# A change to a kernel

A Trainium2 kernel in raw Bass. Each change is traced through the code before it is run; then its result is given, and at the end why.

## The inputs

From the reference program:

~~~python
kernel_name = 'mk_gnn_preln_d2_gnn_r8_7c408c'
~~~

The reference program's inputs, by name, type and shape:

~~~text
x: float32 [6250, 256]
src: int32 [200000]
dst: int32 [200000]
edge_attr_64: float32 [200000, 64]
edge_type_16: int32 [200000]
edge_weight1: float32 [200000, 1]
L0_gnn_Wq: float32 [256, 256]
L0_gnn_Wk: float32 [256, 256]
L0_gnn_Wv: float32 [256, 256]
L0_gnn_W1: float32 [64, 256]
L0_gnn_b1: float32 [256]
L0_gnn_W2: float32 [256, 8]
L0_gnn_b2: float32 [8]
L0_gnn_Wo: float32 [256, 256]
L0_gnn_bo: float32 [256]
L1_gnn_weight: float32 [16, 256, 256]
L1_gnn_gate_weight: float32 [16, 256, 1]
~~~

## The kernel

This version passes the check below. Parts that the changes do not touch are left out, as marked.

~~~python
from contextlib import ExitStack
import concourse.bass as bass
from concourse import mybir
F32 = mybir.dt.float32
BF16 = mybir.dt.bfloat16
I32 = mybir.dt.int32
ALU = mybir.AluOpType
ACT = mybir.ActivationFunctionType
AX = mybir.AxisListType
P = 128
N, E, D, H, FE, RELS = 6250, 200000, 256, 8, 64, 16
HD = D // H
HD1 = HD + 1
BLOCKS = -(-N // P)
NPAD = BLOCKS * P
LAST_ROWS = N - (BLOCKS - 1) * P
GE = 2 * P
GROUPS = 16 * BLOCKS
FULL_GROUPS = E // GE
TAIL = E - FULL_GROUPS * GE
EPAD = GROUPS * GE
U = 4
STEPS = GROUPS + BLOCKS - 1
ITERS = STEPS // U
CHUNKS = GROUPS // U
TSTEPS = STEPS + U
TCOLS = 2 * TSTEPS
GCOLS = 2 * GROUPS
PADNODE = NPAD - 1
BIG = 1.0e30
EPS = 1.0e-5
Q32 = P // U
R = 8
CH = STEPS // R
KV = D + H * HD1
PENS = 770
LINE = 44
LINES = 160
WIN = 16 * (2 + 1 + 2 + U)
assert STEPS % (2 * R) == 0 and GROUPS % U == 0 and GROUPS * GE >= E and PADNODE >= N
def wait(eng, sem, value):
    if isinstance(value, int) and value <= 0:
        return
    eng.wait_ge(sem, value)
def hold(eng, sem, value, passed):
    eng.wait_ge(sem, value)
    eng.sem_inc(passed, 1)
def build(nc, x, src, dst, edge_attr, edge_type, edge_weight, wq, wk, wv, w1, b1, w2, b2, wo, bo,
          rel_w, gate_w, out):
    kv_d = nc.dram_tensor("kv_d", [NPAD, KV], F32, kind="Internal").ap()
    dstrow_d = nc.dram_tensor("dstrow_d", [TSTEPS, 2 * P], BF16, kind="Internal").ap()
    pens_d = nc.dram_tensor("pens_d", [TSTEPS, PENS], BF16, kind="Internal").ap()
    line_d = nc.dram_tensor("line_d", [1, CH, LINES], F32, kind="Internal").ap()
    src_d = nc.dram_tensor("src_d", [P, TCOLS], I32, kind="Internal").ap()
# ... lines 55 to 61 stand in the diff
            return ctx.enter_context(nc.sbuf_tensor(name, shape, dt))
        t = {}
        t["dst"] = sb("t_dst", [P, TCOLS])
        t["steps"] = sb("t_steps", [P, TSTEPS], I32)
        t["block"] = t["steps"][0:1, :]
        t["groups"] = t["steps"][32:33, :]
        t["gbase"] = t["steps"][64:65, 0:CH]
        t["iota"] = sb("t_iota", [P, P])
        t["node"] = sb("t_node", [P, 1])
        t["ident"] = sb("t_ident", [P, P])
        t["eps"] = sb("t_eps", [P, 1])
        t["one"] = sb("t_one", [P, 1])
        edge_tables(nc, t, src, dst, edge_type, edge_weight, dstrow_d, pens_d, line_d, src_d, rel_d, norm_d, past_d)
        with ExitStack() as att_ctx:
            att = att_ctx.enter_context(nc.sbuf_tensor("att", [P, BLOCKS, H, HD1], F32, side="right"))
            with nc.sbuf_tensor("q", [P, BLOCKS, D], F32) as q:
                node_projections(nc, t, q, att, x, wq, wk, wv, kv_d)
                attend(nc, t, q, att, edge_attr, w1, b1, w2, b2, kv_d, mlp_d, dstrow_d, pens_d, line_d, src_d)
            with nc.sbuf_tensor("x1", [P, BLOCKS, D], F32) as x1:
                messages(nc, t, att, x1, x, wo, bo, rel_w, gate_w, msg_d)
                att_ctx.close()
                message_sums(nc, t, x1, msg_d, rel_d, norm_d, past_d, out)
def phase(nc):
    ctx = ExitStack()
    sems = []
    def clear():
        nc.clear_and_free_semaphores(sems)
        nc.all_engine_barrier()
    ctx.callback(clear)
    def sb(name, shape, dt=F32):
        return ctx.enter_context(nc.sbuf_tensor(name, shape, dt))
    def ps(name, shape, dt=F32):
        return ctx.enter_context(nc.psum_tensor(name, shape, dt))
    def sem(name, n=None):
        if n is None:
            sems.append(nc.alloc_semaphore(name))
            return sems[-1]
        return [sem(f"{name}{i}") for i in range(n)]
    return ctx, sb, ps, sem
def edge_tables(nc, t, src, dst, edge_type, edge_weight, dstrow_d, pens_d, line_d, src_d, rel_d, norm_d, past_d):
    ctx, sb, ps, sem = phase(nc)
    J = -(-GROUPS // P)
    FULL_J = FULL_GROUPS // P
    REST = FULL_GROUPS - FULL_J * P
    PADROWS = GROUPS - FULL_J * P
    with ctx:
# ... lines 108 to 146 left out
        turned = [ps(f"turned{i}", [P, 512]) for i in range(4)]
        count = [ps(f"count{i}", [P, 512]) for i in range(2)]
        joint = [ps(f"joint{i}", [P, 512]) for i in range(2)]
# ... lines 150 to 185 left out
        def _(sp):
# ... lines 187 to 203 left out
            with nc.allow_non_contiguous_dma(reason="784 numbers"):
                sp.dma_start(past_d[:, 0:FULL_J * P].rearrange("a (j p) -> (a p) j", p=P), past[:, 0:FULL_J]).then_inc(stored, 16)
                sp.dma_start(past_d[:, FULL_J * P:GROUPS].rearrange("a p -> p a"), past[0:PADROWS, FULL_J:FULL_J + 1]).then_inc(stored, 16)
# ... lines 207 to 234 left out
        def _(pe):
# ... lines 236 to 246 left out
            for n, (f, to, half, k) in enumerate(jobs):
                if n >= 4:
                    pe.wait_ge(turned_taken if n >= 8 else dst_taken, n - 7 if n >= 8 else n - 3)
                if n < STEP_JOBS:
                    for i, (j, a, b) in enumerate(spans(half, BLOCKS - 1)):
                        rows = P if j < FULL_J else PADROWS
                        last = nc.tensor.matmul(turned[n % 4][:, a - half * HS:b - half * HS], f[0:rows, j, k::2], pick[0:rows, j, a:b],
                                                start=(i == 0), stop=(b == half * HS + HS), skip_group_check=True)
# ... lines 255 to 262 left out
            def on_line(to, half, column, shift, first, last):
                parts = [(j, max(a, j * P + shift), b) for j, a, b in spans(half, BLOCKS - 1 + shift) if max(a, j * P + shift) < b]
                for i, (j, a, b) in enumerate(parts):
                    rows = P if j < FULL_J else PADROWS
                    done = nc.tensor.matmul(to[0:1, a - half * HS:b - half * HS], column[0:rows, j:j + 1], pick[0:rows, j, a - shift:b - shift],
                                            start=(first and i == 0), stop=(last and i == len(parts) - 1), skip_group_check=True)
# ... lines 269 to 284 left out
        def _(act):
            for n, (f, to, half, k) in enumerate(jobs):
# ... lines 287 to 289 left out
                a, b = (half * HS, half * HS + HS) if n < STEP_JOBS else (half * HG, min(half * HG + HG, GROUPS))
# ... lines 291 to 300 left out
        def _(dve):
# ... lines 302 to 333 left out
            for half in range(2):
# ... lines 335 to 339 left out
                nc.vector.tensor_scalar(t["gbase"][:, c0:c1], count[half][64:65, R * c0 - a:HS:R][:, 0:c1 - c0], float(GROUPS - R), None, ALU.min)
# ... lines 341 to 370 left out
            nc.vector.tensor_scalar(base[:, :, :], step_of(grpf, 0)[:, :, 0:1], float(GROUPS - R), None, ALU.min)
# ... lines 372 to 384 left out
def blocks_loop(eng, body, last=BLOCKS):
# ... lines 386 to 392 left out
def node_projections(nc, t, q, att, x, wq, wk, wv, kv_d):
    ctx, sb, ps, sem = phase(nc)
# ... lines 395 to 401 left out
    with ctx:
# ... lines 403 to 411 left out
        turned = [ps(f"xT{i}", [P, 512]) for i in range(2)]
        qq = [ps(f"qq{i}", [P, 512]) for i in range(3)]
        kv = [ps(f"kv{i}", [P, 512]) for i in range(3)]
# ... lines 415 to 436 left out
        def _(sp):
            def load(i):
# ... lines 439 to 441 left out
                rows = x[bass.ds(i * (B * P), full * P), :].rearrange("(j p) d -> p j d", p=P)
# ... lines 443 to 450 left out
            def stores(i):
                for j in range(B):
                    n = B * i + j
                    sp.wait_ge(kv_ready, n + 1)
                    sp.dma_start(kv_d[bass.ds(n * P, P), :], kvo[:, j, :]).then_inc(kv_stored[j], 16)
# ... lines 456 to 471 left out
        def _(dve):
# ... lines 473 to 490 left out
            def iteration(i, more):
                for j in range(B):
                    if more:
# ... lines 494 to 497 left out
                        elif j == 2:
# ... lines 499 to 501 left out
                        elif j == 3:
                            aggregate(i + 1, (3, 4, 5, 6))
                        elif j == 5:
# ... lines 505 to 507 left out
                        elif j == 6:
# ... lines 509 to 522 left out
        def _(act):
            def root(i):
                act.wait_ge(mv_ready, B * (i + 1))
                nc.scalar.activation(std[:, :, :], mv[:, :, 1:2], ACT.Sqrt, bias=t["eps"][:, 0:1]).then_inc(std_ready, 1)
            def take_turned(n, j):
                act.wait_ge(turned_ready, n + 1)
                wait(act, proj_ready, n + 1 - BACK[j])
                nc.scalar.activation(hT[:, SLOT[j], :, :], turned[TURN[j]][:, 0:2 * P].rearrange("p (c n) -> p c n", c=2),
                                     ACT.Relu).then_inc(hT_ready, 1)
            def iteration(i, more):
                for j in range(B):
# ... lines 534 to 540 left out
                    nc.scalar.activation(q[:, bass.ds(n, 1), :].rearrange("p a d -> p (a d)"), qq[s][:, 0:D], ACT.Copy,
# ... lines 542 to 549 left out
            take_turned(0, 0)
            batches(act, iteration)
        @block.tensor
        def _(pe):
            def turn(n, j):
                pe.wait_ge(xn_ready, n + 1)
                wait(pe, hT_ready, n + 1 - TURN_BACK[j])
                for c in range(2):
                    last = nc.tensor.transpose(turned[TURN[j]][:, c * P:(c + 1) * P], xn[:, j, c * P:(c + 1) * P], t["ident"][:, :])
                last.then_inc(turned_ready, 1)
            def iteration(i, more):
                for j in range(B):
                    n = B * i + j
                    s = SLOT[j]
                    if j < B - 1 or more:
                        turn(n + 1, (j + 1) % B)
                    pe.wait_ge(hT_ready, n + 1)
                    wait(pe, kv_ready, n + 1 - BACK[j])
                    for c in range(2):
                        nc.tensor.matmul(qq[s][:, 0:D], hT[:, s, c, :], w[:, c, 0:D], start=(c == 0), stop=(c == 1))
                    for c in range(2):
                        last = nc.tensor.matmul(kv[s][:, :], hT[:, s, c, :], w[:, c, D:3 * D], start=(c == 0), stop=(c == 1))
                    last.then_inc(proj_ready, 1)
            pe.wait_ge(w_in, 48)
            turn(0, 0)
            batches(pe, iteration)
IN_RANGE = "counted on the chip: s - BLOCKS < group(s) <= s and below GROUPS, block(s) = s - group(s)"
def block_of(nc, eng, t, s):
    return nc.values_load(t["block"][0:1, bass.ds(s, 1)], engines=(eng.engine,), min_val=0, max_val=BLOCKS - 1,
                          skip_runtime_bounds_check_because=IN_RANGE)
IN_RANGE = "counted on the chip: s - BLOCKS < group(s) <= s and below GROUPS, block(s) = s - group(s)"
def block_of(nc, eng, t, s):
    return nc.values_load(t["block"][:, bass.ds(s, 1)], engines=(eng.engine,), min_val=0, max_val=BLOCKS - 1,
                          skip_runtime_bounds_check_because=IN_RANGE)
SLOTS = 2 * R
LATE = R + 3
PICKS = 4
HOTS2 = 2
PASSES = STEPS // SLOTS
def attend(nc, t, q, att, edge_attr, w1, b1, w2, b2, kv_d, mlp_d, dstrow_d, pens_d, line_d, src_d):
    ctx, sb, ps, sem = phase(nc)
    RH = R * H
    with ctx:
        w1s = sb("w1s", [P, D])
        w2s = sb("w2s", [P, 2, Q32])
        b1s = sb("b1s", [P, 2])
# ... lines 596 to 603 stand in the diff
        far_dst = sb("far_dst", [P, 2, P])
        onehot = sb("onehot", [P, HOTS2, 2, P])
        idx = sb("idx", [P, 2, 2 * R], I32)
# ... lines 607 to 613 stand in the diff
        less_head = sb("less_head", [RH, R, H])
        place = sb("place", [RH, R, H])
        firstmax = sb("firstmax", [1, H, R])
        fwd = sb("fwd", [RH, GE])
        top = sb("top", [RH, GE])
        lastmax = sb("lastmax", [1, H, R + 1])
        carried = sb("carried", [1, H, R + 1])
        onward = sb("onward", [1, H, R])
        before = sb("before", [1, RH])
        after = sb("after", [1, RH])
        newmax = sb("newmax", [1, H])
        fall = sb("fall", [1, H])
        first_node = sb("first_node", [1, P])
# ... lines 627 to 633 stand in the diff
        p_soft = ps("p_soft", [P, 512])
        p_score = p_soft[0:RH, 0:GE]
        p_back = p_soft[:, GE:GE + 2 * RH]
        p_line = p_soft[0:1, GE + 2 * RH:GE + 4 * RH]
        p_ends = p_soft[0:RH, GE + 2 * RH:GE + 2 * RH + 2]
        p_scale = p_soft[:, GE + 2 * RH + H:GE + 2 * RH + 2 * H]
        w_in = sem("w1_in")
        w2_cleared = sem("w2_cleared")
        cleared = sem("at_cleared")
# ... lines 643 to 650 stand in the diff
        dsts_in = sem("dsts_in", 2)
        idx_in = sem("kv_idx_in", 2)
        emlp_in = sem("emlp_in")
        pens_in = sem("pens_in")
        line_in = sem("line_in")
        shift_in = sem("shift_in")
        place_ready = sem("place_ready")
        gathered = sem("kv_in", SLOTS)
        far_ready = sem("far_ready")
        pick_ready = sem("pickT_ready")
        fard_ready = sem("fard_ready")
        hot_ready = sem("hot_ready")
        q_done = sem("q_done")
        prod_done = sem("prod_done")
        dots_done = sem("dots_done")
        score_done = sem("score_done")
        fwd_done = sem("fwd_done")
        top_done = sem("top_done")
        line_up = sem("line_up")
        link = sem("line_link")
        line_done = sem("line_done")
        line_down = sem("line_down")
        ends_link = sem("ends_link")
        drop_done = sem("drop_done")
        drop_turned = sem("drop_turned")
        scale_ready = sem("scale_ready")
        wgt_ready = sem("wgt_ready")
        weighed = sem("weighed")
        summed = sem("summed")
        added = sem("added")
        scaled = sem("scaled")
        pool_go = sem("at_pool_go")
        dve_go = sem("at_dve_go")
        pe_go = sem("at_pe_go")
        block = ctx.enter_context(nc.Block())
        acc = att[:, :, :, :].rearrange("p b h c -> p b (h c)")
        chunks = edge_attr[0:FULL_GROUPS * GE, :].rearrange("(g p k) f -> p g (k f)", p=P, k=2)
        def first(i):
            return isinstance(i, int) and i == 0
        def passes(eng, body):
            body(0)
            with eng.Fori(1, CHUNKS // 4 - 2) as i:
                body(i)
            for i in range(CHUNKS // 4 - 2, PASSES + 1):
                body(i)
        def is_step(s):
            return not isinstance(s, int) or 0 <= s < STEPS
        def is_chunk(c):
            return not isinstance(c, int) or 0 <= c < CH
        def is_quad(m):
            return not isinstance(m, int) or 0 <= m < CHUNKS
        @block.sync
        def _(sp):
            def load_dsts(i, pair):
                if not first(i):
                    sp.wait_ge(pick_ready, U * i + 2 * pair + 2 - U)
                two = dstrow_d[bass.ds(U * i + 2 * pair, 2), :].rearrange("(a s) e -> a (s e)", a=1)
                sp.dma_start(dsts[:, 2 * pair:2 * pair + 2, :].rearrange("p s e -> p (s e)"),
                             two.to_broadcast([P, 4 * P])).then_inc(dsts_in[pair], 16)
            def load_idx(c, half):
                if not (isinstance(c, int) and c < 2):
                    sp.wait_ge(prod_done, R * (c - 1))
                sp.dma_start(idx[:, half, :], src_d[:, bass.ds(2 * R * c, 2 * R)]).then_inc(idx_in[half], 16)
            def load_ef(m):
                if not first(m):
                    sp.wait_ge(ef_turned, m)
                if isinstance(m, int) and m == CHUNKS - 1:
                    g = U * m
                    sp.dma_start(raw[:, 0:FULL_GROUPS - g, :], chunks[:, g:FULL_GROUPS, :]).then_inc(ef_in, 16)
                    sp.dma_start(raw[0:TAIL // 2, FULL_GROUPS - g, :],
                                 edge_attr[FULL_GROUPS * GE:E, :].rearrange("(p k) f -> p (k f)", k=2)).then_inc(ef_in, 16)
                else:
# ... lines 723 to 729 stand in the diff
                    sp.wait_ge(score_done, c)
# ... lines 731 to 737 stand in the diff
                    sp.wait_ge(drop_done, c)
                sp.dma_start(pens[:, :], pens_d[bass.ds(R * c, R), :].unsqueeze(1).to_broadcast([R, H, PENS])).then_inc(pens_in, 16)
                sp.dma_start(line[:, :], line_d[:, bass.ds(c, 1), 0:LINES - R].rearrange("a c e -> a (c e)")).then_inc(line_in, 16)
            def body(i):
                for v in range(U):
                    m = U * i + v
                    if is_step(U * m + U):
                        load_dsts(m + 1, 0)
# ... lines 746 to 758 stand in the diff
            for k in range(2):
                sp.dma_start(w1s[k * FE:(k + 1) * FE, :], w1[:, :]).then_inc(w_in, 16)
            with nc.allow_non_contiguous_dma(reason="256 numbers"):
                sp.dma_start(b1s[:, :], b1.rearrange("(c p) -> p c", p=P)).then_inc(w_in, 16)
                sp.wait_ge(w2_cleared, 2)
                for half in range(2):
                    sp.dma_start(w2s[:, half, 0:Q32:Q32 // H], w2[half * P:(half + 1) * P, :]).then_inc(w_in, 16)
                for g in range(U):
# ... lines 767 to 774 stand in the diff
        def _(pool):
            def body(i):
                for u in range(SLOTS):
                    if not is_step(SLOTS * i + u):
                        return
                    half = u // R
                    if u % R == 0:
                        hold(pool, idx_in[half], 16 * (i + 1), pool_go)
                    if not first(i):
                        hold(pool, summed, SLOTS * i + u + 1 - SLOTS, pool_go)
                    for k in range(2):
                        c = 2 * (u % R) + k
                        pool.indirect_dma_start(rows[:, u, k, :], None, kv_d[:, :],
                                                bass.IndirectOffsetOnAxis(idx[:, half, c:c + 1], 0)).then_inc(gathered[u], 16)
            pool.memset(w2s[:, :, :], 0.0).then_inc(w2_cleared, 1)
            pool.memset(b2s[:, :], 0.0).then_inc(w2_cleared, 1)
            pool.memset(lastmax[:, :, 0:1], -BIG).then_inc(cleared, 1)
            pool.memset(after[:, :], -BIG).then_inc(cleared, 1)
            for h in range(H):
                pool.memset(less_head[:, :, h:h + 1], -float(h)).then_inc(cleared, 1)
            passes(pool, body)
        @block.scalar
        def _(act):
# ... lines 798 to 814 stand in the diff
                    act.wait_ge(dsts_in[u // 2], 16 * (n + 1))
                if not first(s):
                    act.wait_ge(pick_ready, s)
                nc.scalar.activation(far_node[:, :], dsts[:, u, :], ACT.Abs, scale=-1.0, bias=t["node"][:, 0:1]).then_inc(far_ready, 1)
            def pick(s, u):
                act.wait_ge(far_ready, s + 1)
                if not (isinstance(s, int) and s < PICKS):
                    act.wait_ge(q_done, s + 1 - PICKS)
                nc.scalar.activation(pickT[:, u, :], far_node[:, :], ACT.Relu, scale=-1.0,
                                     bias=t["one"][:, 0:1]).then_inc(pick_ready, 1)
            def measure_dst(s):
                if not first(s):
                    act.wait_ge(hot_ready, s)
                for k in range(2):
                    nc.scalar.activation(far_dst[:, k, :], t["iota"][:, :], ACT.Abs, scale=-1.0,
                                         bias=t["dst"][:, bass.ds(2 * s + k, 1)]).then_inc(fard_ready, 1)
            def hot(s, x):
                act.wait_ge(fard_ready, 2 * s + 2)
                if not (isinstance(s, int) and s < HOTS2):
                    act.wait_ge(summed, s + 1 - HOTS2)
                nc.scalar.activation(onehot[:, x, :, :], far_dst[:, :, :], ACT.Relu, scale=-1.0,
                                     bias=t["one"][:, 0:1]).then_inc(hot_ready, 1)
            def weights(c, x):
                act.wait_ge(drop_turned, c + 1)
                if not first(c):
                    act.wait_ge(scaled, c)
                nc.scalar.activation(scale[:, :], p_scale, ACT.Exp).then_inc(scale_ready, 1)
                if not (isinstance(c, int) and c < 2):
                    act.wait_ge(weighed, R * (c - 1))
                nc.scalar.activation(wgt[:, x, :, :, :].rearrange("p k r h -> p k (r h)"),
                                     p_back.rearrange("p (k e) -> p k e", k=2), ACT.Exp).then_inc(wgt_ready, 1)
            def body(i):
                for u in range(SLOTS):
                    s = SLOTS * i + u
                    m = U * i + u // U
                    c = 2 * i + u // R - 1
                    if is_step(s + 3):
# ... lines 852 to 864 stand in the diff
                        hot(s - LATE, (u - LATE) % HOTS2)
                    if u % R == 3 and is_chunk(c):
                        weights(c, (u // R - 1) % 2)
            for s in range(3):
                measure(s, s, 0)
# ... lines 870 to 904 stand in the diff
                pe.wait_ge(pick_ready, s + 1)
                if not (isinstance(s, int) and s < 2):
                    pe.wait_ge(prod_done, s - 1)
                for k in range(2):
                    last = nc.tensor.matmul(p_q[u % 2][:, k * D:(k + 1) * D], pickT[:, u % PICKS, k * P:(k + 1) * P],
# ... lines 910 to 916 stand in the diff
                    hold(pe, wgt_ready, c, pe_go)
# ... lines 918 to 925 stand in the diff
                nc.tensor.transpose(p_line[:, RH:2 * RH], top[:, GE - 1:GE], t["ident"][0:RH, 0:RH]).then_inc(line_up, 1)
            def down(c):
                hold(pe, line_done, c + 1, pe_go)
                nc.tensor.transpose(p_ends[:, 0:1], before[:, :], t["ident"][0:1, 0:1])
                nc.tensor.transpose(p_ends[:, 1:2], after[:, :], t["ident"][0:1, 0:1])
                nc.tensor.matmul(p_scale, first_node[:, :], fall[:, :], start=True, stop=True).then_inc(line_down, 1)
            def turn_drop(c):
                hold(pe, drop_done, c + 1, pe_go)
                for k in range(2):
                    last = nc.tensor.transpose(p_back[:, k * RH:(k + 1) * RH], fwd[:, k::2], t["ident"][0:RH, 0:RH])
                last.then_inc(drop_turned, 1)
            def add_up(s, u):
                pe.wait_ge(hot_ready, s + 1)
                pe.wait_ge(weighed, s + 1)
                if not (isinstance(s, int) and s < 2):
                    pe.wait_ge(added, s - 1)
                for k in range(2):
                    last = nc.tensor.matmul(sums[u % 2][:, 0:KV - D], onehot[:, u % HOTS2, k, :], rows[:, u % SLOTS, k, D:KV],
                                            start=(k == 0), stop=(k == 1))
                last.then_inc(summed, 1)
            def body(i):
                for u in range(SLOTS):
                    s = SLOTS * i + u
                    m = U * i + u // U
                    c = 2 * i + u // R - 1
                    if is_step(s + 1):
                        select(s + 1, u + 1)
                    if is_chunk(c) and u % R < 4:
                        if u % R == 0:
                            score(c, (u // R - 1) % 2)
                        elif u % R == 1:
                            up(c)
                        elif u % R == 2:
# ... lines 959 to 974 stand in the diff
            pe.wait_ge(w_in, WIN)
            turn_ef(0)
# ... lines 977 to 984 stand in the diff
            def dot(s, u, n, x):
                dve.wait_ge(q_done, s + 1)
                dve.wait_ge(gathered[u], 32 * (n + 1))
                if not first(s):
                    dve.wait_ge(dots_done, s)
                nc.vector.tensor_tensor(prod[:, :, :], p_q[u % 2][:, :].rearrange("p (k d) -> p k d", k=2), rows[:, u, :, 0:D],
                                        ALU.mult).then_inc(prod_done, 1)
                dve.wait_ge(prod_done, s + 1)
                if u % R == 0 and not (isinstance(s, int) and s < 2 * R):
                    dve.wait_ge(score_done, n * 2 + u // R - 1)
                nc.vector.tensor_reduce(dots[:, x, :, u % R, :], prod[:, :, :].rearrange("p k (h c) -> p k h c", h=H),
                                        AX.X, ALU.add).then_inc(dots_done, 1)
            def scans(c):
                hold(dve, score_done, c + 1, dve_go)
                hold(dve, pens_in, 16 * (c + 1), dve_go)
                if not first(c):
                    hold(dve, drop_turned, c, dve_go)
                nc.vector.tensor_tensor_scan(fwd[:, :], pens[:, 0:GE], p_score, -BIG, ALU.add, ALU.max).then_inc(fwd_done, 1)
                hold(dve, fwd_done, c + 1, dve_go)
                nc.vector.tensor_tensor_scan(top[:, ::-1], pens[:, 1:GE + 1][:, ::-1], fwd[:, ::-1], -BIG, ALU.add, ALU.max).then_inc(top_done, 1)
            LINKS = 9
            def chain(c, s0):
                def linked(n, scan=False):
                    if scan:
                        hold(dve, link, LINKS * c + n, dve_go)
                    else:
                        dve.wait_ge(link, LINKS * c + n)
                flat = lambda x: x[:, :, :].rearrange("a h r -> a (h r)")
                by_head = lambda x: x.rearrange("a (r h) -> a h r", h=H)
                pen = lambda x, w: line[:, x:x + w].unsqueeze(1).to_broadcast([1, H, w])
                hold(dve, line_in, 16 * (c + 1), dve_go)
                dve.wait_ge(line_up, c + 1)
                nc.vector.tensor_copy(lastmax[:, :, 1:R + 1], by_head(p_line[:, RH:2 * RH])).then_inc(link, 1)
                nc.vector.tensor_copy(firstmax[:, :, :], by_head(p_line[:, 0:RH])[:, :, ::-1]).then_inc(link, 1)
                nc.vector.tensor_scalar(first_node[:, :], t["iota"][0:1, :], t["dst"][0:1, bass.ds(2 * s0, 1)], None,
                                        ALU.is_equal).then_inc(link, 1)
                linked(1, True)
                nc.vector.tensor_tensor_scan(flat(carried), line[:, 0:H * (R + 1)], flat(lastmax), -BIG, ALU.add, ALU.max).then_inc(link, 1)
                linked(2, True)
                nc.vector.tensor_tensor_scan(flat(onward), line[:, H * (R + 1):H * (2 * R + 1)], flat(firstmax), -BIG, ALU.add, ALU.max).then_inc(link, 1)
                linked(4)
                nc.vector.tensor_tensor(by_head(before[:, :]), carried[:, :, 0:R], pen(136, R), ALU.add).then_inc(link, 1)
                nc.vector.tensor_copy(lastmax[:, :, 0:1], carried[:, :, R:R + 1]).then_inc(link, 1)
                linked(5)
                nc.vector.tensor_tensor(by_head(after[:, :])[:, :, 0:R - 1], onward[:, :, R - 2::-1], pen(144, R - 1),
                                        ALU.add).then_inc(link, 1)
# ... lines 1031 to 1034 left out
            def put(c):
                dve.wait_ge(shift_in, 16 * (c + 1))
                if not first(c):
                    dve.wait_ge(score_done, c)
                nc.vector.scalar_tensor_tensor(out=place[:, :, :], in0=shift[:, :].unsqueeze(2).to_broadcast([RH, R, H]),
                                               scalar=t["node"][0:RH, 0:1], in1=less_head[:, :, :], op0=ALU.subtract,
                                               op1=ALU.is_equal).then_inc(place_ready, 1)
            def drop(c):
# ... lines 1043 to 1051 left out
                nc.vector.tensor_tensor(fwd[:, :], p_score, top[:, :], ALU.subtract).then_inc(drop_done, 1)
# ... lines 1053 to 1057 left out
            def rescale(s, c):
                b = block_of(nc, dve, t, s)
                dve.wait_ge(scale_ready, c + 1)
                if not first(s):
                    dve.wait_ge(added, s)
                to = att[:, bass.ds(b, 1), :, :].rearrange("p b h c -> p (b h) c")
                nc.vector.tensor_tensor(to, to, scale[:, :].unsqueeze(2).to_broadcast([P, H, HD1]), ALU.mult).then_inc(scaled, 1)
            def add(s, u, c):
# ... lines 1066 to 1069 left out
                if not first(s):
                    dve.wait_ge(added, s)
                to = acc[:, bass.ds(b, 1), :]
                nc.vector.tensor_tensor(to, to, sums[u % 2][:, 0:KV - D].unsqueeze(1), ALU.add).then_inc(added, 1)
            def body(i):
                for u in range(SLOTS):
# ... lines 1076 to 1081 left out
                    if is_chunk(c) and u % R < 3:
                        if u % R == 0:
                            scans(c)
                        elif u % R == 1:
# ... lines 1086 to 1101 left out
GTURNS = GROUPS // RING
# ... lines 1103 to 1106 left out
assert STEPS % RING == 0 and GROUPS % RING == 0 and TSTEPS >= STEPS
def messages(nc, t, att, x1, x, wo, bo, rel_w, gate_w, msg_d):
    ctx, sb, ps, sem = phase(nc)
    QUARTERS = 4
    with ctx:
# ... lines 1112 to 1129 left out
        p_oT = ps("p_oT", [P, 512])
        p_o = ps("p_o", [P, 512])
        p_xT = ps("p_xT", [P, 512])
        p_g = ps("p_g", [P, 512])
        p_m = [ps(f"p_m{i}", [P, 512]) for i in range(4)]
# ... lines 1135 to 1170 left out
        def _(sp):
            def load(b, s, n, rows=P):
                wait(sp, x1_ready, b - 1)
                sp.dma_start(xin[0:rows, s, :], x[bass.ds(b * P, rows), :]).then_inc(x_in[s], 16)
            def store(b):
                for q in range(QUARTERS):
# ... lines 1177 to 1179 left out
                    sp.dma_start(table[bass.ds(b * P, P), 4 * q:4 * q + 4, :], msg[:, 4 * q:4 * q + 4, :]).then_inc(msg_stored[q], 16)
# ... lines 1181 to 1215 left out
        def _(dve):
            def normalise(b, s, n):
                a = att[:, bass.ds(b, 1), :, :].rearrange("p b h c -> p (b h) c")
# ... lines 1219 to 1223 left out
            def residual(b, s, n):
                to = x1[:, bass.ds(b, 1), :].rearrange("p b d -> p (b d)")
# ... lines 1226 to 1232 left out
            def layer_norm(b, s, n):
                to = x1[:, bass.ds(b, 1), :].rearrange("p b d -> p (b d)")
# ... lines 1235 to 1260 left out
        def _(act):
# ... lines 1262 to 1264 left out
            def root(b, s, n):
                act.wait_ge(ln_link, 3 * b + 2)
                nc.scalar.activation(std[:, :], mv[:, 1:2], ACT.Sqrt, bias=t["eps"][:, 0:1]).then_inc(std_ready, 1)
            def take_hT(b, s, n):
                act.wait_ge(xT_done, b + 1)
                nc.scalar.activation(hT[:, s, :, :], p_xT[:, 0:2 * P].rearrange("p (c n) -> p c n", c=2), ACT.Relu).then_inc(hT_ready, 1)
# ... lines 1271 to 1358 left out
def group_sums(nc, t, x1, msg_d, rel_d, norm_d, past_d, agg, out):
    ctx, sb, ps, sem = phase(nc)
    with ctx:
# ... lines 1362 to 1365 left out
        past = sb("m_past", [1, GROUPS], I32)
        sums = [ps(f"m_sums{i}", [P, 512]) for i in range(BANKS)]
# ... lines 1368 to 1387 left out
        def _(pool):
            def body(i):
                for u in range(RING):
# ... lines 1391 to 1394 left out
                    for k in range(2):
                        c = 2 * (u % 2) + k
                        pool.indirect_dma_start(rows[:, u, k, :], None, msg_d[:, :],
                                                bass.IndirectOffsetOnAxis(idx[:, u // 2, c:c + 1], 0)).then_inc(gathered[u], 16)
            turns(pool, body, GTURNS)
        @block.sync
        def _(sp):
            def free(g):
                done = nc.values_load(past[:, bass.ds(g, 1)], engines=(sp.engine,), min_val=1, max_val=STEPS,
                                      skip_runtime_bounds_check_because=IN_RANGE)
                hold(sp, summed, done & 1023, freed)
            def body(i):
                for v in range(PAIRS_IN_RING):
# ... lines 1408 to 1411 left out
                    sp.dma_start(idx[:, v, :], rel_d[:, bass.ds(2 * g, 4)]).then_inc(idx_in[v], 16)
# ... lines 1413 to 1415 left out
                    elif v == 0:
# ... lines 1417 to 1428 left out
        def _(act):
            def body(i):
                for u in range(RING):
                    g = RING * i + u
                    act.wait_ge(gathered[u], 32 * (i + 1))
                    for k in range(2):
                        last = nc.scalar.activation(rows[:, u, k, :], rows[:, u, k, :], ACT.Copy, scale=norm[:, bass.ds(2 * g + k, 1)])
# ... lines 1436 to 1439 left out
        def _(pe):
            def body(i):
                for u in range(RING):
                    s = RING * i + u
                    groups = nc.values_load(t["groups"][:, bass.ds(s, 1)], engines=(pe.engine,), min_val=1, max_val=GROUPS,
# ... lines 1445 to 1449 left out
                    for k in range(2):
                        last = nc.tensor.matmul(sums[u % BANKS][:, 0:D], onehot[:, u % HOTS, k, :],
                                                rows[:, bass.ds((groups + RING - 1) & (RING - 1), 1), k, :].rearrange("p a d -> p (a d)"),
# ... lines 1453 to 1456 left out
        def _(dve):
            def prepare(i, u):
# ... lines 1459 to 1461 left out
                nc.vector.tensor_tensor(onehot[:, u % HOTS, :, :], t["iota"][:, :].unsqueeze(1).to_broadcast([P, 2, P]),
                                        t["dst"][:, bass.ds(2 * s, 2)].unsqueeze(2).to_broadcast([P, 2, P]),
                                        ALU.is_equal).then_inc(onehot_ready, 1)
            def add(s, u):
# ... lines 1466 to 1469 left out
                to = agg[:, bass.ds(b, 1), :]
                nc.vector.tensor_tensor(to, to, sums[u % BANKS][:, 0:D].unsqueeze(1), ALU.add).then_inc(added, 1)
                if isinstance(s, int) and s >= GROUPS - 1:
                    leave(s - GROUPS + 1, s)
# ... lines 1474 to 1497 left out
def kernel(**inputs):
# ... lines 1499 to 1504 left out
    for name in _INS:
        a = _np.ascontiguousarray(inputs[name])
        arrays[f"in_{name}_dram"] = a
        args.append(nc.dram_tensor(f"in_{name}_dram", a.shape, _mybir.dt.from_np(a.dtype), kind="ExternalInput").ap())
    args.append(nc.dram_tensor("out_0_dram", (N, D), F32, kind="ExternalOutput").ap())
# ... lines 1510 to 1512 left out
~~~

## The check

Each version is built for the chip and then run in the instruction-level simulator with its race detector on. The run must end, and the outputs must be finite and agree with the reference within bounds. A version can fail by a data race, a semaphore race, a deadlock, NaN or inf, wrong values, a read of memory that it has not written, or a refusal by the build. The simulator fills memory that was never written with NaN and refuses most reads of bytes that still belong to an earlier tile.

## Change 1, to the kernel above

~~~diff
--- before.py
+++ after.py
@@ -55,7 +55,7 @@
     rel_d = nc.dram_tensor("rel_d", [P, GCOLS], I32, kind="Internal").ap()
     norm_d = nc.dram_tensor("norm_d", [P, GCOLS], F32, kind="Internal").ap()
     past_d = nc.dram_tensor("past_d", [1, GROUPS], I32, kind="Internal").ap()
-    mlp_d = nc.dram_tensor("mlp_d", [GROUPS * H, GE], F32, kind="Internal").ap()
+    mlp_d = nc.dram_tensor("mlp_d", [GROUPS * 2 * H, P], F32, kind="Internal").ap()
     msg_d = nc.dram_tensor("msg_d", [RELS * NPAD, D], F32, kind="Internal").ap()
     with ExitStack() as ctx:
         def sb(name, shape, dt=F32):
@@ -596,8 +596,8 @@
         b2s = sb("b2s", [P, 1])
         raw = sb("ef_raw", [P, U, P])
         efT = sb("efT", [P, U, P])
-        hid = sb("hid", [P, 2, U, P])
-        mlp = sb("mlp", [P, P, 2])
+        hid = sb("hid", [P, 2, 2, 2, P])
+        mlp = sb("mlp", [P, 2, P])
         dsts = sb("dsts", [P, U, 2 * P], BF16)
         far_node = sb("far_node", [P, 2 * P])
         pickT = sb("pickT", [P, PICKS, 2 * P])
@@ -607,7 +607,7 @@
         rows = sb("kv_rows", [P, SLOTS, 2, KV])
         prod = sb("prod", [P, 2, D])
         dots = sb("dots", [P, 2, 2, R, H])
-        emlp = sb("emlp", [RH, GE])
+        emlp = sb("emlp", [RH, 2, P])
         pens = sb("pens", [RH, PENS], BF16)
         line = sb("line", [1, LINES - R])
         shift = sb("shift", [RH, R])
@@ -627,7 +627,9 @@
         ends = sb("ends", [RH, 2])
         wgt = sb("wgt", [P, 2, 2, R, H])
         scale = sb("scale", [P, H])
-        p_hid = [ps(f"p_hid{i}", [P, 512]) for i in range(2)]
+        hid_banks = ps("p_hid", [P, 1024])
+        p_hid = [hid_banks[:, 0:512], hid_banks[:, 512:1024]]
+        both = hid_banks[:, :].rearrange("p (k e) -> p k e", k=2)
         p_mlp = ps("p_mlp", [P, 512])
         p_q = [ps(f"p_q{i}", [P, 512]) for i in range(2)]
         sums = [ps(f"sums{i}", [P, 512]) for i in range(2)]
@@ -643,8 +645,8 @@
         ef_in = sem("ef_in")
         ef_turned = sem("ef_turned")
         efT_ready = sem("efT_ready")
-        hid_done = sem("hid_done", 2)
-        hid_ready = sem("hid_ready", 2)
+        hid_done = sem("hid_done")
+        hid_ready = sem("hid_ready")
         mlp_done = sem("mlp_done")
         mlp_taken = sem("mlp_taken")
         mlp_stored = sem("mlp_stored")
@@ -723,7 +725,8 @@
                     sp.dma_start(raw[:, :, :], chunks[:, bass.ds(U * m, U), :]).then_inc(ef_in, 16)
             def store_mlp(m):
                 sp.wait_ge(mlp_taken, m + 1)
-                sp.dma_start(mlp_d[bass.ds(U * H * m, U * H), :], mlp[0:P:Q32 // H, :, :].rearrange("r p k -> r (p k)")).then_inc(mlp_stored, 16)
+                sp.dma_start(mlp_d[bass.ds(2 * U * H * m, 2 * U * H), :].rearrange("(j r) e -> r j e", j=2),
+                             mlp[0:P:Q32 // H, :, :]).then_inc(mlp_stored, 16)
             def load_chunk(c, quads):
                 sp.wait_ge(mlp_stored, 16 * quads)
                 if not first(c):
@@ -731,7 +734,9 @@
                     sp.wait_ge(place_ready, c)
                 g = nc.values_load(t["gbase"][:, bass.ds(c, 1)], engines=(sp.engine,), min_val=0, max_val=GROUPS - R,
                                    skip_runtime_bounds_check_because=IN_RANGE)
-                sp.dma_start(emlp[:, :], mlp_d[bass.ds(H * g, RH), :]).then_inc(emlp_in, 16)
+                rows_of = mlp_d[bass.ds(2 * H * g, 2 * RH), :].rearrange("(r k h) e -> k r h e", k=2, h=H)
+                for k in range(2):
+                    sp.dma_start(emlp[:, k, :], rows_of[k]).then_inc(emlp_in, 16)
                 sp.dma_start(shift[:, :], line_d[:, bass.ds(c, 1), LINES - R:LINES].rearrange("a c e -> (a c) e")
                              .to_broadcast([RH, R])).then_inc(shift_in, 16)
                 if not first(c):
@@ -746,13 +751,13 @@
                         load_dsts(m + 1, 1)
                     if v % 2 == 0 and is_chunk(2 * i + v // 2 + 1):
                         load_idx(2 * i + v // 2 + 1, (v // 2 + 1) % 2)
+                    if is_quad(m + 2):
+                        load_ef(m + 2)
+                    if is_quad(m):
+                        store_mlp(m)
                     if v % 2 == 1 and is_chunk(2 * i + v // 2):
                         quads = m + 1 if not isinstance(m, int) else min(m + 1, CHUNKS)
                         load_chunk(2 * i + v // 2, quads)
-                    if is_quad(m + 3):
-                        load_ef(m + 3)
-                    if is_quad(m + 1):
-                        store_mlp(m + 1)
             load_idx(0, 0)
             for pair in range(2):
                 load_dsts(0, pair)
@@ -767,8 +772,6 @@
                     sp.dma_start(b2s[g * Q32:(g + 1) * Q32:Q32 // H, :], b2.rearrange("(h a) -> h a", a=1)).then_inc(w_in, 16)
             load_ef(0)
             load_ef(1)
-            store_mlp(0)
-            load_ef(2)
             passes(sp, body)
             sp.wait_ge(mlp_stored, 16 * CHUNKS)
         @block.gpsimd
@@ -798,17 +801,16 @@
             def take_ef(m):
                 act.wait_ge(ef_turned, m + 1)
                 nc.scalar.activation(efT[:, :, :], p_hid[0][:, :].rearrange("p (g e) -> p g e", g=U), ACT.Copy).then_inc(efT_ready, 1)
-            def take_hidden(m, half):
-                act.wait_ge(hid_done[half], m + 1)
-                for k in range(2):
-                    nc.scalar.activation(hid[:, k, :, :], p_hid[k][:, :].rearrange("p (g e) -> p g e", g=U), ACT.Relu,
-                                         bias=b1s[:, half:half + 1]).then_inc(hid_ready[half], 1)
+            def take_hidden(pair):
+                act.wait_ge(hid_done, pair + 1)
+                for half in range(2):
+                    nc.scalar.activation(hid[:, half, :, :, :].rearrange("p k g e -> p k (g e)"), both[:, :, half * GE:(half + 1) * GE], ACT.Relu,
+                                         bias=b1s[:, half:half + 1]).then_inc(hid_ready, 1)
             def take_mlp(m):
                 act.wait_ge(mlp_done, m + 1)
                 if not first(m):
                     act.wait_ge(mlp_stored, 16 * m)
-                nc.scalar.activation(mlp[:, :, :].rearrange("r p k -> r k p"),
-                                     p_mlp[:, 0:2 * P].rearrange("r (k p) -> r k p", k=2),
+                nc.scalar.activation(mlp[:, :, :], p_mlp[:, 0:2 * P].rearrange("r (j p) -> r j p", j=2),
                                      ACT.Identity, bias=b2s[:, :]).then_inc(mlp_taken, 1)
             def measure(s, u, n):
                 if u % 2 == 0:
@@ -852,13 +854,12 @@
                         measure(s + 3, (u + 3) % U, m + (u % U + 3) // U)
                     if is_step(s - LATE):
                         measure_dst(s - LATE)
-                    if is_quad(m + 1):
-                        if u % U < 2:
-                            take_hidden(m + 1, u % U)
-                        elif u % U == 2:
-                            take_mlp(m + 1)
-                    if u % U == 3 and is_quad(m + 2):
-                        take_ef(m + 2)
+                    if u % U == 0 and is_quad(m + 1):
+                        take_ef(m + 1)
+                    if u % U == 1 and is_quad(m):
+                        take_mlp(m)
+                    if u % 2 == 1 and is_quad(m + 1):
+                        take_hidden(2 * (m + 1) + u % U // 2)
                     if is_step(s + 3):
                         pick(s + 3, (u + 3) % PICKS)
                     if is_step(s - LATE):
@@ -870,35 +871,40 @@
                 pick(s, s)
             act.wait_ge(w_in, WIN)
             take_ef(0)
-            take_hidden(0, 0)
-            take_hidden(0, 1)
-            take_mlp(0)
-            take_ef(1)
+            take_hidden(0)
+            take_hidden(1)
             passes(act, body)
         @block.tensor
         def _(pe):
             def turn_ef(m):
                 pe.wait_ge(ef_in, 16 * (m + 1) if not (isinstance(m, int) and m == CHUNKS - 1) else 16 * (CHUNKS + 1))
+                if not first(m):
+                    pe.wait_ge(hid_ready, 4 * m - 1)
                 for g in range(U):
                     last = nc.tensor.transpose(p_hid[0][:, g * P:(g + 1) * P], raw[:, g, :], t["ident"][:, :])
                 last.then_inc(ef_turned, 1)
-            def hidden(m, half):
-                if half == 0:
+            def hidden(m, j):
+                if j == 0:
                     pe.wait_ge(efT_ready, m + 1)
-                for k in range(2):
-                    last = nc.tensor.matmul(p_hid[k][:, :], w1s[k * FE:(k + 1) * FE, half * P:(half + 1) * P],
-                                            efT[k * FE:(k + 1) * FE, :, :], start=True, stop=True)
-                last.then_inc(hid_done[half], 1)
-            def mlp_out(m, half):
-                if half == 0 and not first(m):
+                if not (first(m) and j == 0):
+                    pe.wait_ge(hid_ready, 4 * m + 2 * j)
+                for half in range(2):
+                    for k in range(2):
+                        last = nc.tensor.matmul(p_hid[k][:, half * GE:(half + 1) * GE], w1s[k * FE:(k + 1) * FE, half * P:(half + 1) * P],
+                                                efT[k * FE:(k + 1) * FE, 2 * j:2 * j + 2, :], start=True, stop=True)
+                last.then_inc(hid_done, 1)
+            def mlp_out(m, j):
+                if j == 0 and not first(m):
                     pe.wait_ge(mlp_taken, m)
-                pe.wait_ge(hid_ready[half], 2 * m + 2)
-                for k in range(2):
-                    for g in range(U):
-                        last = nc.tensor.matmul(p_mlp[g * Q32:(g + 1) * Q32, k * P:(k + 1) * P], w2s[:, half, :],
-                                                hid[:, k, g, :], start=(half == 0 and k == 0), stop=(half == 1),
-                                                skip_group_check=True)
-                if half == 1:
+                pe.wait_ge(hid_ready, 4 * m + 2 * j + 2)
+                for half in range(2):
+                    for g in range(2):
+                        for k in range(2):
+                            c = 2 * g + k
+                            last = nc.tensor.matmul(p_mlp[c * Q32:(c + 1) * Q32, j * P:(j + 1) * P], w2s[:, half, :],
+                                                    hid[:, half, k, g, :], start=(half == 0), stop=(half == 1),
+                                                    skip_group_check=True)
+                if j == 1:
                     last.then_inc(mlp_done, 1)
             def select(s, u):
                 b = block_of(nc, pe, t, s)
@@ -910,7 +916,7 @@
                                             q[:, bass.ds(b, 1), :], start=True, stop=True)
                 last.then_inc(q_done, 1)
             def score(c, x):
-                pe.wait_ge(emlp_in, 16 * (c + 1))
+                pe.wait_ge(emlp_in, 32 * (c + 1))
                 hold(pe, place_ready, c + 1, pe_go)
                 hold(pe, dots_done, R * (c + 1), pe_go)
                 if not first(c):
@@ -918,8 +924,10 @@
                 for k in range(2):
                     nc.tensor.matmul(p_score[:, k::2], dots[:, x, k, :, :].rearrange("p r h -> p (r h)"), t["ident"][:, :],
                                      start=(k == 0), stop=False, skip_group_check=True)
-                nc.tensor.matmul(p_score, place[:, :, :].rearrange("g r h -> g (r h)"), emlp[:, :], start=False, stop=True,
-                                 skip_group_check=True).then_inc(score_done, 1)
+                for k in range(2):
+                    last = nc.tensor.matmul(p_score[:, k::2], place[:, :, :].rearrange("g r h -> g (r h)"), emlp[:, k, :],
+                                            start=False, stop=(k == 1), skip_group_check=True)
+                last.then_inc(score_done, 1)
             def up(c):
                 hold(pe, top_done, c + 1, pe_go)
                 nc.tensor.transpose(p_line[:, 0:RH], top[:, 0:1], t["ident"][0:RH, 0:RH])
@@ -959,16 +967,14 @@
                             down(c)
                         else:
                             turn_drop(c)
-                    if is_quad(m + 1):
-                        if u % U == 0:
-                            hidden(m + 1, 0)
-                        elif u % U == 1:
-                            mlp_out(m + 1, 0)
-                            hidden(m + 1, 1)
-                        elif u % U == 2:
-                            mlp_out(m + 1, 1)
-                    if u % U == 2 and is_quad(m + 2):
-                        turn_ef(m + 2)
+                    if u % U == 0 and is_quad(m + 1):
+                        turn_ef(m + 1)
+                    if u % U == 1 and is_quad(m):
+                        mlp_out(m, 1)
+                    if u % U == 3 and is_quad(m + 1):
+                        mlp_out(m + 1, 0)
+                    if u % 2 == 1 and is_quad(m + 1):
+                        hidden(m + 1, u % U // 2)
                     if is_step(s - LATE - 1):
                         add_up(s - LATE - 1, u - LATE - 1)
             select(0, 0)
@@ -977,8 +983,6 @@
             hidden(0, 0)
             mlp_out(0, 0)
             hidden(0, 1)
-            mlp_out(0, 1)
-            turn_ef(1)
             passes(pe, body)
         @block.vector
         def _(dve):
~~~

### Trace

**Step 1. Diff inventory.**
- `mlp_d` becomes `[GROUPS*2*H, P]`, with the same bytes.
- `hid` becomes `[P,2,2,2,P]`, `mlp` `[P,2,P]`, `emlp` `[RH,2,P]`. Sizes stay equal.
- PSUM: one tensor `p_hid` `[P,1024]`, two 512-column slices, and a view `both`.
- `hid_done` and `hid_ready` become single semaphores.
- `store_mlp` writes 64 rows of 128. `load_chunk` uses two DMAs into `emlp`.
- The SP body order changes, and the pre-loop store and third load go.
- ACT: `take_hidden(pair)` reads both banks, `take_mlp` is contiguous, and loop positions move.
- PE: new waits in `turn_ef` and `hidden`, pairwise `hidden` and `mlp_out`, `emlp_in` counted by 32, and `score` with two final matmuls.

**Step 2. Constants.** BLOCKS=49, GROUPS=784, CHUNKS=196, STEPS=832, CH=104, PASSES=52. `Fori(1, 47)` reaches i=46, so m goes up to 187 and m+2=189 is a real quad. Bodies 47 to 52 are unrolled, and `is_quad` cuts there at 196.

**Step 3. Does the DRAM layout agree on both sides?** `mlp_out` puts c=2g+k at partitions 32c, columns j*128. The stride-4 partition slice gives r=16g+8k+h, so the store row is 64m+32j+r = 16*(4m+2j+g)+8k+h. The load takes 128 rows from 16g, split `(r k h)`, which is the same formula. Pairing `[R,H,P]` with a `[64,P]` destination resembles the kept `pens` load, whose broadcast source is `[R,H,PENS]` for `[64,PENS]`. Element counts agree: 8*8*128 = 64*128. The largest start, g=776, ends at row 12544=784*16.

**Step 4. Banks and operands.** p_hid 2, p_mlp 1, p_q 2, sums 2, p_soft 1: eight banks. Each `hidden` matmul writes 256 columns within one bank. The activation reads `[P,2,256]` across two banks; the Trainium skill's advanced-details page says one instruction may read multiple PSUM banks on trn2. Its output `hid[:, half]` folded has the same shape.

**Step 5. Are partial sums lost in `p_mlp`?** For a pair, half 0 starts each quadrant c once and half 1 adds. Pair j=1 starts again in that quadrant and clears bits, but j=0 has already finished both halves and its data stay. In `score`, the first start at k=0 clears the bank; k=1 overwrites odd columns; the two `emlp` matmuls then add on even and odd columns. The sums remain whole.

**Step 6. Is `hid` overwritten too early?** `take_hidden(pair)` waits `hid_done >= pair+1`. On PE the order is `mlp_out(0,0)`, `hidden(0,1)`; then `mlp_out(m,1)`, `hidden(m+1,0)`; then `mlp_out(m+1,0)`, `hidden(m+1,1)`. The tensor-engine page states that matmuls complete in program order, so `hid_done` for a pair implies that the previous pair's reads of `hid` are over. That wait covers it.

**Step 7. `efT`.** `take_ef(m+1)` waits `ef_turned >= m+2`, signalled by transposes issued after `hidden(m,1)`. The old `efT` readers have completed by then.

**Step 8. Is `p_hid` released before the next transposes?** Each `take_hidden` issues two activations, and each has `.then_inc(hid_ready, 1)`. Two pairs per quad make four increments. After quad 0, the values are 1 (pair 0, half 0), 2 (pair 0, half 1), 3 (pair 1, half 0), 4 (pair 1, half 1).

`turn_ef(1)` waits `hid_ready, 4 * m - 1` = 3. At 3, the last activation may still be reading `both[:, :, 256:512]`, which includes columns 256 to 511 of bank `p_hid[0]`. The four transposes write columns 0 to 511 of that same bank. Transposes g=2 and g=3 overwrite exactly the columns being read, while g=0 and g=1 touch the same bank at the same time.

**Step 9. Does another wait supply the missing increment?** On the first trip PE has run `hidden(0,1)`, which waits for 2, then enters body slot 0. `select(1,1)` waits `pick_ready >= 2`; the pre-loop picks precede `take_hidden(1)` on ACT. `ef_in` comes from `load_ef(1)`, which waits only for `ef_turned >= 1`. Neither follows the fourth activation. `mlp_out(0,1)` does wait for 4, but it is issued in slot 1, after the transposes.

**Step 10. Middle trip.** Quad M=q+1 has its last `take_hidden` in ACT slot 4q+3, before `pick(4q+6)`. PE `turn_ef(M+1)` sits in slot 4q+4, after `select(4q+5)`, which requires `pick_ready >= 4q+6`. That comes from `pick(4q+5)`, in ACT slot 4q+2, before the activation in question. When that slot also has `score`, its `wgt_ready` wait concerns an older weight activation, while `place_ready`, `dots_done` and `emlp_in` come through older DVE and DMA work. The wait on 4(M+1)-1 is thus again one short. The last turn, m=195, waits 779 where quad 194 ends at 780.

**Step 11. `hidden` itself.** It waits `4*m+2*j`: 2 for (0,1), 4 for (1,0), 6 for (1,1). These are full counts, but for (1,0) the wait falls after the transposes.

**Step 12. Could the new order stall?** Slot 0: turn, `take_ef`. Slot 1: `mlp_out(m,1)`, `take_mlp(m)`, `hidden(m+1,0)`, `take_hidden`. Slot 3: `mlp_out(m+1,0)`, `hidden(m+1,1)`, `take_hidden`. Each wait names earlier work. SP now stores quad m before `load_chunk` asks for m+1 stores: at v=1 chunk 0 needs 2 and stores 0 and 1 have been issued. Chunk 2i needs quads through 4i+1, exactly m+1. No cycle appears.

**Step 13. `emlp` overwrite and count.** Two DMAs of 16 per chunk match `32*(c+1)`. Their reuse is held by `score_done >= c`, incremented by the last `score` matmul. `mlp` reuse is held by `mlp_stored >= 16*m`.

**Step 14. Weighing.** Layout, flags, buffer reuse and progress all hold. The one fault is the `p_hid[0]` release: PE transposes may write while ACT's second-half activation of the preceding pair reads the same columns and bank. It first appears at `turn_ef(1)` and depends on no data. The race detector should report this unordered read and write on PSUM before output values are compared.

Verdict before the run: it fails with a data race (chance of passing: 5 in 100).

### Result

The version failed with a data race.

~~~text
PsumBankConflict: PSUM bank conflict (core 0): PE WRITE(p_hid) and the earlier Activation READ(p_hid) both use PSUM bank 0, partitions 0-31, and nothing orders them: the earlier instruction is Activation instruction #240 and engine PE is only synchronized with Activation instructions through #239.
Prior Instruction I-2966 : ACT Activation out=[dt.float32@hid_set+512:[[1024, 128], [1, 512]]] in=[dt.float32@p_hid_set+256:[[1024, 128], [512, 2], [1, 256]], dt.float32@b1s_set+1:[[2, 128], [1, 1]], 1, 0] func=ActivationFunctionType.Relu  update:S[hid_ready]++1
Current Instruction I-4877 :  PE Matmult wait:S[hid_ready]>=3 out=[dt.float32@p_hid_set:[[1024, 128], [1, 128]]] in=[dt.float32@t_ident_set:[[128, 128], [1, 128]], dt.float32@ef_raw_set:[[512, 128], [1, 128]]] start_tensor_calc=True stop_tensor_calc=True is_transpose=True tile_size=(128, 128) tile_position=(0, 0) 
~~~

## Trying a fix

Steps 8 to 10 found it: `4 * m - 1` gives the PE matmult's `hid_ready` >= 3, so Activation is known through #239, while #240 still reads both banks from `p_hid_set+256`. A repair can count all four increments of the preceding quad.

~~~diff
--- before.py
+++ after.py
@@ -880,5 +880,5 @@
                 pe.wait_ge(ef_in, 16 * (m + 1) if not (isinstance(m, int) and m == CHUNKS - 1) else 16 * (CHUNKS + 1))
                 if not first(m):
-                    pe.wait_ge(hid_ready, 4 * m - 1)
+                    pe.wait_ge(hid_ready, 4 * m)
                 for g in range(U):
                     last = nc.tensor.transpose(p_hid[0][:, g * P:(g + 1) * P], raw[:, g, :], t["ident"][:, :])
~~~

With `4 * m`, the transposes follow every activation of the preceding quad, so both reads of `p_hid[0]` are over. The stricter wait names `take_hidden` of the preceding fourth slot, which needs only `hidden` already issued on PE, so no cycle appears. The waits in `hidden` and `mlp_out` already use full counts. The remaining risk is a second fault behind this one, in the new `emlp` layout or the moved SP work; recounting rows and waits shows none. Chance of passing: 90 in 100.

The patched version passed the check.

The pass confirms that the full count orders the transposes behind the last read; the patched version was not run on a chip. It cures the fault and gives up the unsafe overlap. Issuing `mlp_out(m, 1)` before `turn_ef(m + 1)` would also supply the wait. "needs only `hidden`" is too narrow: `take_hidden` also follows earlier waits on Activation, such as `summed` in `hot`; the pass shows that no cycle follows. "both reads" counts too few: all four `take_hidden` activations of a quad read `p_hid[0]`, and the full count covers all four.

## Why change 1 failed

The deciding rule is that accesses by two engines to one PSUM bank and quadrant need an order; the message and the Trainium skill's PSUM page both give it. By that page, an overlap raises `PSUM_COLLISION` and colliding reads mostly return wrong data, so the result on a chip can be wrong too. Before the change, `mlp_out(m + 1, 1)` waited for both increments of `hid_ready[1]` ahead of `turn_ef(m + 2)`.

The trace in hindsight. Step 8 decided it, and steps 9 and 10 closed the ways out: no other wait orders the turn on the first trip or in the middle. The message confirms the first turn. The pass of the patched version shows, in the simulator, no second fault in the `mlp_d` layout, the two-bank read, the accumulation flags, the reuse of `hid`, `efT` and `emlp`, or progress. Step 3 rested the `emlp` DMA pairing partly on its resemblance to the `pens` load; the pass settles that the build accepts it.

To carry over. Before one engine rewrites a PSUM bank that another engine reads, require the count through the last read of that bank and quadrant, or another wait that already orders the write behind that read. A reordering can take such an implied wait away. Check by bank and quadrant, since a reader of other columns in the same bank still conflicts.
